# A change to a kernel

A Trainium2 kernel in raw Bass. Each change is traced through the code before it is run; then its result is given, and at the end why.

## The inputs

From the reference program:

~~~python
kernel_name = 'mk_lm_tower_d2_tok_ids256_r4_230e69'
~~~

The reference program's inputs, by name, type and shape:

~~~text
x: int32 [2, 1024]
L0_tok_W: float32 [50257, 64]
L0_attn_Wq: float32 [64, 64]
L0_attn_Wkv: float32 [128, 64]
L0_attn_Wproj: float32 [64, 64]
L0_attn_bproj: float32 [64]
L0_ffn_ln1_w: float32 [64]
L0_ffn_ln2_w: float32 [64]
L0_ffn_wq: float32 [64, 64]
L0_ffn_wk: float32 [32, 64]
L0_ffn_wv: float32 [32, 64]
L0_ffn_wo: float32 [64, 64]
L0_ffn_router_w: float32 [8, 64]
L0_ffn_w1: float32 [8, 170, 64]
L0_ffn_w2: float32 [8, 64, 170]
L0_ffn_w3: float32 [8, 170, 64]
L1_attn_u_w: float32 [192, 64]
L1_attn_u_b: float32 [192]
L1_attn_v_w: float32 [192, 64]
L1_attn_v_b: float32 [192]
L1_attn_o_w: float32 [64, 192]
L1_attn_o_b: float32 [64]
L1_attn_t_w: float32 [64, 64]
L1_attn_t_b: float32 [64]
L1_attn_pos_w: float32 [8, 1]
L1_attn_pos_b: float32 [8]
L1_attn_rpe_lw: float32 [3, 8, 8]
L1_attn_rpe_lb: float32 [3, 8]
L1_attn_out_w: float32 [192, 8]
L1_attn_out_b: float32 [192]
L1_ffn_weight: float32 [64, 64]
L1_ffn_bias: float32 [64]
~~~

## The kernel

This version passes the check below. Parts that the changes do not touch are left out, as marked.

~~~python
from contextlib import ExitStack
import numpy as np
# ... lines 3 to 9 stand in the diff
ACT = mybir.ActivationFunctionType
AXX = mybir.AxisListType.X
P = 128
B, N, C = 2, 1024, 64
NT = N // P
H1 = 8
NH, NKV, HD = 4, 2, 16
NE, HID = 8, 170
NPAIR = NE // 2
# ... lines 19 to 22 left out
L = N // 2
# ... lines 24 to 26 left out
V_TILES = (0, 2, 1, 3, 4, 6, 5, 7)
STREAM_WINDOW = (1, 2, 0)
# ... lines 29 to 35 stand in the diff
EARLY_AF = 5
GR = R + 1
NEG = -1.0e30
NTERM = 6
Q_SLOTS = ((1, 4, 1), (4, 6, 1), (0, 1, 1))
K_SLOTS = ((0, 5, 2), (1, 6, 4), (3, 4, 1))
MROW = HD * NTERM
# ... lines 43 to 50 stand in the diff
SUMMED = ALL_PAIRS - 2
DUOS = {(n, n3): None for n in range(ALL_PAIRS) for n3 in range(3)}
DUOS[4, 1], DUOS[5, 1] = 0, 1
# ... lines 54 to 56 left out
TOP_UNITS = [(0, 0, (0, 1, 2, 3)), (0, 1, (0, 1)), (0, 1, (2, 3)), (1, 1, (0, 1)), (1, 1, (2, 3)), (1, 0, (0, 1, 2, 3))]
# ... lines 58 to 66 left out
ROW_ITEMS = [row_items(c, heads) for _, c, heads in TOP_UNITS]
COL_UNITS = [(0, 0, 0), (0, 0, 1), (0, 1, 0), (0, 1, 1), (1, 1, 0), (1, 1, 1), (1, 0, 0), (1, 0, 1)]
TOP_OF = [0, 0, 1, 2, 3, 4, 5, 5]
COL_STEPS = [(k, j) for k, (_, c, _) in enumerate(COL_UNITS) for j in range(4 * c + 4)]
# ... lines 71 to 84 left out
RING_BANKS = (0, 1, 6)
RING_BESIDE = (2, 2, 2, 2, 2, 3, 0, 3, 1, 3, 2, 2, 3, 1, 3, 1, 2, 2, 3, 1, 3, 3, 2, 1,
               0, 2, 1, 3, 0, 3, 1, 1, 2, 0, 0, 2, 2, 1, 0, 0, 1, 1, 3, 3, 1, 0, 0, 12)
# ... lines 88 to 97 stand in the diff
ORDER = list(RING[:COLS_FROM])
_todo = list(RING[COLS_FROM:])
# ... lines 100 to 111 left out
RING_ORDER = [x for x in ORDER if x[0] not in ("cols", "pv", "norm")]
RING_LAST = {bank: max(n for n in range(len(RING_ORDER)) if RING_BANKS[n % 3] == bank) + 1 for bank in RING_BANKS}
WCOLS = {}
_at = 0
for _n, _w in (("q1", P), ("kv1", 2 * P), ("proj1", P), ("q2", P), ("q2r", P), ("k2", 64), ("k2r", 64), ("v2", 64),
               ("wo2", P), ("v3", 2 * D1), ("u3", 2 * D1), ("o3", 3 * P), ("t3", P), ("w4", P),
               ("bproj", P), ("ub", 2 * D1), ("vb", 2 * D1), ("ob", P), ("tb", P), ("b4", P), ("ln2", P),
               ("ln1", 1), ("mask_c", P), ("mask_k", 16), ("eidx", P), ("enum", P)):
# ... lines 120 to 122 left out
RCOLS = {}
_at = 0
for _n, _w in (("lag", 2 * P), ("ones", P), ("l0", P), ("l1", P), ("l2", P), ("pw", 1), ("pb", 1), ("b0", 1), ("b1", 1),
               ("b2", 1), ("outw", NW * D1), ("alt", NM * 2)):
    RCOLS[_n] = (_at, _at + _w)
    _at += _w
# ... lines 129 to 139 stand in the diff
    shape[dim] = n
    return v.broadcast_to(shape)
def build(nc, idx, emb, pe, wpack, rpack, epack, ident, bfc, rope, tm, tu, tk, out):
    with ExitStack() as ctx:
        def sb(name, shape, dt=F32):
            return ctx.enter_context(nc.sbuf_tensor(name, shape, dt))
        def sem(name):
            return ctx.enter_context(nc.semaphore(name))
        ps = ctx.enter_context(nc.psum_tensor("ps", [P, 8, 512], F32))
# ... lines 149 to 152 left out
        idt = sb("idt", [P, P])
        bfc_s = sb("bfc_s", [P, 4 * P + B * NPAIR * P], BF16)
        arena = sb("arena", [P, 2 * NT * N])
# ... lines 156 to 158 left out
        xc = sb("xc", [P, NT, B, C])
        sq = sb("sq", [P, NT, B, C])
        x1 = sb("x1", [P, NT, B, C])
        xT = sb("xT", [P, N])
        st = sb("st", [P, 12, NT * B])
        rw = sb("rw", [P, 8, NT * B * NE])
        def W(name, lo=0, hi=None):
            a, b = WCOLS[name]
            return w[:, a + lo:(b if hi is None else a + hi)]
        def RP(name):
            a, b = RCOLS[name]
            return rp[:, a:b]
# ... lines 171 to 179 stand in the diff
            a = 3 * P + (b * NPAIR + pr) * P
            return bfc_s[:, a:a + P]
        def plan(region, *parts):
            at, views = 0, []
            for shape, dt in parts:
                cols = int(np.prod(shape)) // (2 if dt == BF16 else 1)
                v = region[:, at:at + cols]
                at += cols
                v = v if dt == F32 else v.bitcast(dt)
                names = ["a", "b", "c", "d"][:len(shape)]
                if len(shape) > 1:
                    v = v.rearrange("p (%s) -> p %s" % (" ".join(names), " ".join(names)),
                                    **dict(zip(names[1:], shape[1:])))
                views.append(v)
# ... lines 194 to 207 stand in the diff
        gt2 = sb("gt2", [P, P])
        af = sb("af", [P, NK, 2, NW, D1])
        afx = sb("afx", [P, 2, NW, D1])
        cbd = sb("cbd", [P, 144])
# ... lines 212 to 214 left out
        mrow = sb("mrow", [48, 2, P], BF16)
        mpc = sb("mpc", [P, 2, 48], BF16)
        wpc = sb("wpc", [P, NT, 3, 32], BF16)
        unused = sb("unused", [1, 16])
# ... lines 219 to 228 stand in the diff
        kr, krest = kr_[:, 0:512], kr_[:, 512:N]
# ... lines 230 to 236 stand in the diff
        def S(name):
            if name not in names:
                names[name] = sem(name)
            return names[name]
        def mm(o, l, r, start=True, stop=True, **kw):
            return nc.tensor.matmul(o, l, r, start=start, stop=stop, **kw)
        block = ctx.enter_context(nc.Block())
        @block.sync
        def _(sp):
            sp.dma_start(idx_s[:], idx).then_inc(ld_idx, 16)
            sp.dma_start(rp[:], rpack).then_inc(ld_rp, 16)
            sp.dma_start(idt[:], ident).then_inc(ld_id, 16)
            sp.dma_start(pe_s[:], pe).then_inc(ld_pe, 16)
            sp.dma_start(w[:], wpack).then_inc(ld_w, 16)
            sp.dma_start(rope_s[:], rope).then_inc(ld_rope, 16)
            for c in range(2):
                sp.dma_start(rope_k[64 * c:64 * c + 64], rope[0:64, :, c * 512:(c + 1) * 512]).then_inc(ld_rope, 16)
            sp.dma_start(bfc_s[:], bfc).then_inc(ld_bf, 16)
            at = 3 * P + B * NPAIR * P
            for b in range(B):
                sp.dma_start(kst[MROW:KROWS, b * NKV:b * NKV + NKV].rearrange("p g t -> p (g t)").rearrange("p (n t) -> p n t", t=P),
                             spread(bfc[0:65:32, at:at + P], 1, NKV * N // P)).then_inc(ld_ones, 16)
            for a, (lo, hi) in enumerate(SLICES):
                sp.wait_ge(gathered[a], 16 * B * (hi - lo))
# ... lines 261 to 271 stand in the diff
                             pieces_q[c][at:at + 16].rearrange("p n t -> p (n t)")).then_inc(S("stacks%d" % done), 16)
            def stack_k(b, c, g, done):
                at = 64 * c + 16 * (b * NKV + g)
                sp.dma_start(kst[0:MROW, b * NKV + g, c * 512:(c + 1) * 512],
                             pieces_k[at:at + 16].rearrange("p n t -> p (n t)")).then_inc(S("stacks%d" % done), 16)
            sp.wait_ge(S("q_pieces"), 1)
            sp.wait_ge(S("copies"), 1)
            stack_q(0, 0, 0, 0)
            stack_q(0, 0, 1, 0)
            sp.wait_ge(S("k_pieces"), 1)
# ... lines 282 to 299 left out
            for m, (b, c, heads) in enumerate(TOP_UNITS):
# ... lines 301 to 303 left out
                lo, n = b * NH + heads[0], len(heads)
# ... lines 305 to 311 left out
        def _(pool):
            def step(ins):
                chain[0] += 1
                ins.then_inc(pool_chain, 1)
                pool.wait_ge(pool_chain, chain[0])
# ... lines 317 to 326 left out
            nc.gpsimd.memset(geo[:], 0.0).then_inc(S("constants"), 1)
            pool.wait_ge(S("constants"), CONSTANTS["geo_zero"])
            nc.gpsimd.memset(geo[:, 0, :, R:R + 1], 2.0).then_inc(S("constants"), 1)
            nc.gpsimd.memset(va1[:, :, P:P + 1], 1.0).then_inc(S("constants"), 1)
            pool.wait_ge(S("qmin"), 1)
# ... lines 332 to 363 stand in the diff
                nc.gpsimd.memset(wpc[:], 0.0).then_inc(S("constants"), 1)
                pool.wait_ge(ld_w, 16)
                bias = W("ub", 0, 4 * D1).rearrange("p (x b c) -> p x b c", x=2, b=B)[0:96, :, 0]
                left = xc[0:96].rearrange("p j b c -> p (j b c)")[:, 0:2 * D1].rearrange("p (x c) -> p x c", x=2)
                pool.wait_ge(S("constants"), CONSTANTS["wpc_zero"])
# ... lines 369 to 375 left out
            def top_pieces(m):
                _, c, heads = TOP_UNITS[m]
# ... lines 378 to 389 left out
            def diagonal(n):
# ... lines 391 to 394 left out
                lo = step_from(n)
# ... lines 396 to 406 left out
                    diagonal(x)
            pool.wait_ge(S("powers"), 1)
# ... lines 409 to 414 stand in the diff
                for pr in range(NPAIR):
                    n = t * NPAIR + pr
# ... lines 417 to 420 left out
                    if pr == 0:
                        nc.gpsimd.tensor_copy(z, zp_[:, n % 2, :]).then_inc(S("zsum"), 1)
# ... lines 423 to 436 left out
                nc.gpsimd.tensor_tensor(dst[:, 0], p1[:, 0], p1[:, 1], ALU.subtract).then_inc(S("part"), 1)
                nc.gpsimd.tensor_tensor(dst[:, 1], p2[:, 0], p2[:, 1], ALU.add).then_inc(S("part"), 1)
# ... lines 439 to 442 left out
        def _(pe):
# ... lines 444 to 458 left out
            def keep_warm(n, bank):
                for _ in range(n):
                    mm(ps[:, bank], ident_b, bfc_s[:, 0:512])
# ... lines 462 to 529 left out
            for x, name in enumerate(("k2", "k2r")):
                for c in range(2):
                    ins = mm(ps[64 * c:64 * c + 64, 6 + x], W(name), xT[:, c * 512:(c + 1) * 512],
                             tile_position=(0, 64 * c), skip_group_check=True)
# ... lines 534 to 561 left out
            def score_rows(m, n):
                b, c, _ = TOP_UNITS[m]
                i, heads, key0, wd, part = ROW_ITEMS[m][n]
                for group in STACKS_OF.get((m, n), ()):
                    pe.wait_ge(S("stacks%d" % group), STACKED[group])
                bank = ring_bank()
# ... lines 568 to 574 left out
            def top_transpose(m):
                n = 12 * len(TOP_UNITS[m][2])
                pe.wait_ge(S("top_pieces"), m + 1)
                bank = ring_bank()
                mm(ps[0:n, bank, 0:P], mpc[:, m % 2, 0:n], ident_b).then_inc(S("ring"), 1)
            def score_cols(n):
# ... lines 581 to 588 left out
                lo, bank = step_from(n), 2 + 2 * (n % 2)
# ... lines 590 to 593 left out
            def weighted(pair):
                k, _ = COL_STEPS[2 * pair]
# ... lines 596 to 603 left out
                for x in range(2):
                    n = 2 * pair + x
                    j = COL_STEPS[n][1]
                    lo = 0 if j == 1 else step_from(n)
                    for y in range(2):
                        g = 2 * x + y
                        ins = mm(ps[32 * g:32 * g + 32, 7, lo:512], va2[:, j, b, hp, :], pt[:, n % PT_SLOTS, y, lo:512],
                                 start=(j < 2), stop=(j >= 4 * c + 2), tile_position=(0, 32 * g))
                ins.then_inc(S("pv"), 1)
# ... lines 613 to 619 stand in the diff
                    for hp in range(2):
                        ins = mm(ps[:, bank, j * P + hp * 64:j * P + hp * 64 + 64], yT[:, (k + hp) % 4, j * P:(j + 1) * P], E("ii"))
                ins.then_inc(S("ring"), 1)
            def token_transposes(c):
                for b in range(B):
                    pe.wait_ge(S("ring_read"), RING_ORDER.index(("y", b, c)) + 1)
                bank = ring_bank()
# ... lines 627 to 646 stand in the diff
                bank = ring_bank()
                for j in range(4):
                    ins = mm(ps[:, bank, j * P:(j + 1) * P], xT[:, (4 * c + j) * P:(4 * c + j + 1) * P], W("wo2"))
                ins.then_inc(S("ring"), 1)
            for at, (kind, x, y) in enumerate(ORDER):
# ... lines 652 to 662 left out
                    y_transposes(x, y)
                elif kind == "yT":
# ... lines 665 to 676 stand in the diff
                b, hf = TILES[t]
                n = u_at[0]
                u_at[0] += 1
                if n < 2:
# ... lines 681 to 694 stand in the diff
                b, hf = TILES[t]
                if n == 0:
                    pe.wait_ge(S("wst"), 1)
# ... lines 698 to 706 stand in the diff
                pr = order[n][1]
                if n >= 2:
                    pe.wait_ge(S("zpair"), n - 1)
                pe.wait_ge(S("gated"), 3 * n + 2)
# ... lines 711 to 714 left out
            def down_rest(n):
                pr = order[n][1]
                for k in range(2):
                    r = k ^ (n % 2)
                    ins = mm(ps[64 * k:64 * k + 64, 5 + n % 2], E("w2r", pr * P + 64 * k, pr * P + 64 * k + 64)[64 * r:64 * r + 64],
                             gh[64 * r:64 * r + 64, n % GSLOTS, 2, :], start=False, stop=True,
                             tile_position=(64 * r, 64 * k), skip_group_check=True)
# ... lines 722 to 730 left out
            def weight_transposes(a, bank):
                pe.wait_ge(S("wpc"), 3 if a == 1 else 6)
                for j in range(4 * a, 4 * a + 4):
                    ins = mm(ps[0:96, bank, (j % 4) * P:(j % 4 + 1) * P], wpc[:, j].rearrange("p q e -> p (q e)"), ident_b)
                ins.then_inc(S("wT"), 1)
            def experts_out(t):
                b, hf = TILES[t]
# ... lines 738 to 744 left out
            def last_experts_out():
                for x in range(3):
# ... lines 747 to 750 left out
                    for j in range(4):
                        z = zp_[:, (SUMMED + x - 1) % 2, j * P:(j + 1) * P] if x else zacc[1][:, j * P:(j + 1) * P]
                        ins = mm(ps[:, 0, j * P + 64:j * P + 128], z, E("ii"), start=(x == 0 and j == 0), stop=x == 2,
                                 skip_group_check=True)
                ins.then_inc(S("moe"), 1)
            order = [(t, pr) for t in range(4) for pr in range(NPAIR)]
            for n, (t, pr) in enumerate(order):
                for n3 in range(3):
                    up(t, pr, n3)
# ... lines 760 to 778 stand in the diff
            transposes(x1, 2, S("n3"), S("T3"))
            def uv(n):
                tile = V_TILES[n] if n < NT else n - NT
                at = (tile // 4) * L + (1 - tile // 2 % 2) * (L // 2) + tile % 2 * P
                bank = 4 + 2 * (n % 2) if n < NT else 6
# ... lines 784 to 860 left out
        def _(act):
            chain = [0]
            def step(ins):
                chain[0] += 1
                ins.then_inc(act_chain, 1)
                act.wait_ge(act_chain, chain[0])
# ... lines 867 to 877 left out
            def next_function(func):
                nc.scalar.activation(unused[:, loads[0]:loads[0] + 1], idt[0:1, 0:1], func)
                loads[0] += 1
            act.wait_ge(ld_id, 16)
            next_function(ACT.Sqrt)
            def first_squares(a):
                lo, hi = SLICES[a]
# ... lines 885 to 942 left out
            def piece(n, value, pcs, slots, part, src):
# ... lines 944 to 966 left out
            nc.scalar.copy(afx[:, 0], af[:, 0, 0]).then_inc(S("af_done"), 1)
            def y_copy(k):
                act.wait_ge(S("pv"), UNIT_END[k] // 2)
                if k >= 4:
                    b, c, _ = COL_UNITS[k - 4]
                    act.wait_ge(S("ring"), RING_ORDER.index(("y", b, c)) + 1)
                nc.scalar.copy(yT[:, k % 4], ps[:, 7]).then_inc(S("yT"), 1)
            act.wait_ge(S("ring_read"), RING_ORDER.index(("top", 0, 0)) + 1)
            act.dma_start(qst[MROW:KROWS, 0, 0:NH], mrow[0:12 * NH, 0]).then_inc(S("top_rows0"), 16)
            for n, (k, j) in enumerate(COL_STEPS):
# ... lines 977 to 984 stand in the diff
                nc.scalar.activation(pt[:, n % PT_SLOTS, :, lo:512], ps[:, bank:bank + 2, lo:512], ACT.Exp,
                                     scale=HD ** -0.5).then_inc(S("exp_done"), 1)
                if n - 4 in UNIT_END[:-1]:
                    y_copy(UNIT_END.index(n - 4))
# ... lines 989 to 998 stand in the diff
            def router_exp(a):
                act.wait_ge(S("lmax"), 2 - a)
                half = slice(64 * a, 64 * a + 64)
                nc.scalar.activation(rw[:, 1, half], rw[:, 0, half], ACT.Exp).then_inc(S("lexp"), 1)
            second_squares(1)
# ... lines 1004 to 1010 stand in the diff
            for n in range(ALL_PAIRS):
                for n3 in range(3):
                    m = 3 * n + n3
                    act.wait_ge(S("up"), m + 1)
# ... lines 1015 to 1027 stand in the diff
                        for d in (2 * DUOS[n, n3], 2 * DUOS[n, n3] + 1):
                            act.wait_ge(S("wbp"), d + 1)
# ... lines 1030 to 1035 stand in the diff
                    nc.scalar.copy(wst[0:96, 512:N], ps[0:96, 6]).then_inc(S("wst"), 1)
            next_function(ACT.Sqrt)
            squares(3, xc, (1, 0))
            act.wait_ge(S("mean_squares"), NORMS["var3"])
            nc.scalar.activation(st[:, 3], st[:, 2], ACT.Sqrt).then_inc(S("roots"), 1)
            next_function(ACT.Silu)
            act.wait_ge(S("T3"), 1)
            nc.scalar.copy(xT[:, 0:L // 2], ps[:, 2, 0:L // 2][:, ::-1]).then_inc(S("xT3_lo"), 1)
            nc.scalar.copy(xT[:, L // 2:L], ps[:, 2, L // 2:L]).then_inc(S("xT3_lo"), 1)
# ... lines 1045 to 1048 left out
            for n in range(2 * NT):
                act.wait_ge(S("uv"), n + 1)
                bank = 4 + 2 * (n % 2) if n < NT else 6
# ... lines 1052 to 1080 left out
        def _(dve):
            V = nc.vector
            chain = [0]
            def step(ins):
                chain[0] += 1
                ins.then_inc(dve_chain, 1)
                dve.wait_ge(dve_chain, chain[0])
# ... lines 1088 to 1099 left out
            def half3(t, a):
                return t[:, 4 * a:4 * a + 4].rearrange("p j b c -> p (j b) c")
            def half2(t, a):
                return t[:, 4 * a:4 * a + 4].rearrange("p j b c -> p (j b c)")
            def halfj(t, a):
                return t[:, 4 * a:4 * a + 4].rearrange("p j b c -> p j (b c)")
            def hst(k, a):
                return st[:, k, 8 * a:8 * a + 8]
# ... lines 1108 to 1147 left out
            def embed(a):
                lo, hi = SLICES[a]
# ... lines 1150 to 1156 left out
            def first_sums(a):
                lo, hi = SLICES[a]
# ... lines 1159 to 1233 left out
            dve.wait_ge(S("roots"), NORMS["std2"])
            step(V.reciprocal(st[:, 4], st[:, 3]))
            step(V.tensor_tensor(st[:, 5], st[:, 4], st[:, 4], ALU.mult))
            step(V.tensor_tensor(st[:, 5], st[:, 5], st[:, 1], ALU.mult))
            V.tensor_scalar(st[:, 5], st[:, 5], 1.0 / C, 1e-6, ALU.mult, ALU.add).then_inc(S("mean_squares"), 1)
            step(V.tensor_tensor(flat3(x1), flat3(xc), per_token(st[:, 4]), ALU.mult))
# ... lines 1240 to 1252 stand in the diff
                V.tensor_tensor(dst, ps[:, banks], tables[0], ALU.mult).then_inc(S("rope_read"), 1)
                dve.wait_ge(S("qk2"), 2 * n + 2)
                V.tensor_tensor(rest, ps[:, banks + 1], tables[1], ALU.mult).then_inc(S("rope_read"), 1)
                dve.wait_ge(S("rope_read"), 2 * n + 2)
                V.tensor_tensor(dst, dst, rest, ALU.add).then_inc(S("rotated"), 1)
            def rest_of(value, x, pcs, slots, rest):
                dve.wait_ge(S("rounded"), value)
                V.tensor_tensor(rest, x, pcs[:, slots[0][0]], ALU.subtract).then_inc(S("rest"), 1)
            def last_piece(value, pcs, slots, rest, done):
                dve.wait_ge(S("rounded"), value)
                V.tensor_tensor(pcs[:, slots[2][0]], rest, pcs[:, slots[1][0]], ALU.subtract).then_inc(done, 1)
            turn(0, 4, qr[:, 0:512], tmp[:, 0:512], [rope_s[:, x, 0:512] for x in range(2)])
            turn(1, 6, kr, krest, [rope_k[:, x] for x in range(2)])
            rest_of(1, qr[:, 0:512], pieces_q0, Q_SLOTS, tmp[:, 0:512])
            rest_of(2, kr, pieces_k, K_SLOTS, krest)
# ... lines 1268 to 1274 stand in the diff
            def reduce_rows(n, m, item):
                i, heads, _, wd, part = ROW_ITEMS[m][item]
                at = heads[0] - TOP_UNITS[m][2][0]
                src = ps[:, RING_BANKS[n % 3], 0:len(heads) * wd].rearrange("p (h t) -> p h t", t=wd)
                V.tensor_reduce(top_view(m, part)[:, at:at + len(heads), i], src, AXX, ALU.max, negate=True).then_inc(S("ring_read"), 1)
            def divide(n, b, c):
                y = ps[:, RING_BANKS[n % 3]].rearrange("p (j h d) -> p j h d", j=4, h=NH)
                at = 16 * (2 * b + c)
# ... lines 1283 to 1285 left out
                V.tensor_tensor(sq[:, 4 * c:4 * c + 4, b, :].rearrange("p j (h d) -> p j h d", d=HD), y[:, :, :, 0:HD],
                                spread(dn, 3, HD), ALU.mult).then_inc(S("ring_read"), 1)
            def norm_sums(a):
# ... lines 1289 to 1306 stand in the diff
                    last_piece(6, pieces_q1, Q_SLOTS, tmp[:, 512:N], S("q_pieces"))
                dve.wait_ge(S("ring"), n + 1)
                if kind == "rows":
                    reduce_rows(n, x, y)
                    if y == len(ROW_ITEMS[x]) - 1 and TOP_UNITS[x][1] == 1:
                        cols = 4 * len(TOP_UNITS[x][2])
                        dve.wait_ge(S("ring_read"), n + 1)
                        V.tensor_tensor(rw[:, x, 16:16 + cols], rw[:, x, 0:cols], rw[:, x, 16:16 + cols],
                                        ALU.min).then_inc(S("top_all"), 1)
                elif kind == "top":
# ... lines 1317 to 1319 left out
                    V.tensor_copy(mrow[0:rows, x % 2], ps[0:rows, bank, 0:P]).then_inc(S("ring_read"), 1)
                elif kind == "y":
                    divide(n, x, y)
                elif kind == "yT":
# ... lines 1324 to 1335 stand in the diff
            each = lambda v: spread(v, 2, NE)
            def logit_rests(a):
                g = slice(8 * a, 8 * a + 8)
                dve.wait_ge(S("logits"), 2 - a)
                step(V.tensor_reduce(st[:, 5, g], lg[:, g], AXX, ALU.max))
                V.tensor_tensor(g3(0)[:, g], lg[:, g], each(st[:, 5, g]), ALU.subtract).then_inc(S("lmax"), 1)
            gates = [0]
            def gate():
                m = gates[0]
                gates[0] += 1
                n, n3 = m // 3, m % 3
# ... lines 1347 to 1349 left out
                V.tensor_tensor(gh[:, n % GSLOTS, n3], ps[:, 2 + m % 3], sil[:, m % 2], ALU.mult).then_inc(S("gated"), 1)
            def to_gate(m):
                while gates[0] <= m:
                    n, n3 = gates[0] // 3, gates[0] % 3
                    gate()
                    if DUOS[n, n3] is not None:
                        weigh(2 * DUOS[n, n3])
                        weigh(2 * DUOS[n, n3] + 1)
            def next_gate():
                to_gate(gates[0])
            def choose(a, beside):
# ... lines 1361 to 1392 left out
                step(V.tensor_tensor(r16, w16, pieces_w[0], ALU.subtract))
                V.tensor_copy(pieces_w[1], r16).then_inc(S("wpc"), 1)
                beside()
# ... lines 1396 to 1410 stand in the diff
            centre(3, S("mean_squares"), add_bank(h, 0, S("moe"), (1, 0)), (1, 0))
            dve.wait_ge(S("roots"), NORMS["std3"])
            step(V.reciprocal(st[:, 4], st[:, 3]))
# ... lines 1414 to 1416 left out
            V.tensor_copy(xT[:, L + L // 2:N], ps[:, 3, L // 2:L]).then_inc(S("xT3_hi"), 1)
# ... lines 1418 to 1448 left out
            for unit in range(NB * NU):
# ... lines 1450 to 1456 left out
                at = 4 * (unit // NU) + unit % NU
# ... lines 1458 to 1516 left out
def kernel(**inputs):
# ... lines 1518 to 1531 left out
    def put(name, m):
        lo, hi = WCOLS[name]
# ... lines 1534 to 1565 left out
    def rput(name, m):
        lo, hi = RCOLS[name]
# ... lines 1568 to 1585 left out
        ow[:, d * GR:d * GR + R, d] = a["L1_attn_out_w"].T
        ow[:, d * GR + R, d] = a["L1_attn_out_b"]
# ... lines 1588 to 1602 stand in the diff
    ep[:, ECOLS["w2m"][0]:ECOLS["w2m"][1]] = w2[:, :, :P].transpose(2, 0, 1).reshape(P, -1)
    t = np.zeros((P, NPAIR, 2, C), f32)
    for pr in range(NPAIR):
# ... lines 1606 to 1632 left out
~~~

## The check

Each version is built for the chip and then run in the instruction-level simulator with its race detector on. The run must end, and the outputs must be finite and agree with the reference within bounds. A version can fail by a data race, a semaphore race, a deadlock, NaN or inf, wrong values, a read of memory that it has not written, or a refusal by the build. The simulator fills memory that was never written with NaN and refuses most reads of bytes that still belong to an earlier tile.

## Change 1, to the kernel above

~~~diff
--- before.py
+++ after.py
@@ -3,7 +3,6 @@
 import concourse.bass as bass
 from concourse import mybir
 F32 = mybir.dt.float32
-F32R = mybir.dt.float32r
 BF16 = mybir.dt.bfloat16
 I32 = mybir.dt.int32
 ALU = mybir.AluOpType
@@ -29,7 +28,7 @@
 NU = L // 2 // P
 NM = L // P
 NK = L // P
-CONSTANTS = {n: i + 1 for i, n in enumerate(("geo_zero", "geo_ones", "va1_ones", "va2_zero", "va2_ones", "wst_zero",
+CONSTANTS = {n: i + 1 for i, n in enumerate(("geo_zero", "geo_ones", "va1_ones", "va2_zero", "va2_ones", "pt_zero", "wst_zero",
                                              "wpc_zero"))}
 NORMS = {"var1": 1, "var2": 2, "msq2": 3, "var2b_hi": 4, "var2b_lo": 5, "var3": 6, "var3b": 7, "var4": 8,
          "std1": 1, "std2": 2, "rms2": 3, "rms2b_hi": 4, "rms2b_lo": 5, "std3": 6, "rms3b": 7, "std4": 8}
@@ -43,8 +42,6 @@
 KROWS = MROW + 3
 TOPK_OFF = float(NE)
 SLICES = ((0, 4), (4, 6), (6, 8))
-E_PART = 1027
-LOW_CUTS = (1048, 1560, 2584)
 LAG = 4
 GSLOTS = LAG + 1
 ALL_PAIRS = 4 * NPAIR
@@ -88,10 +85,11 @@
 PV_BEHIND = (2, 3, 5, 5, 5, 7, 6, 6, 5, 6, 7, 4, 5, 6, 6, 5, 5, 5, 5, 4, 5, 4, 4, 5)
 Y_BESIDE = {36: [("y", 0, 0)], 45: [("y", 0, 1), ("y", 1, 1)], 47: [("yT", 1, 0)]}
 TILES = ((0, 1), (1, 1), (0, 0), (1, 0))
-LOW_NORM_TILE = 10
-LOW_LOGITS_DUO = 0
-LOW_EXP_TILE = 16
-LOW_ROUTE_DUO = 4
+WARM_NORM = 10
+LOW_NORM_TILE = 14
+LOW_LOGITS_TILE = 17
+LOW_EXP_DUO = 2
+LOW_ROUTE_TILE = 29
 STACKED = (48, 48, 64, 32, 64, 64, 64)
 STACKS_OF = {(0, 0): (0,), (0, 6): (1,), (1, 0): (2,), (2, 0): (3,), (3, 0): (5, 6), (5, 0): (4,)}
 SLOT_STACKS = {0: (0, 1, 4), 1: (2, 5), 3: (3, 6)}
@@ -129,11 +127,12 @@
 RTOT = _at
 ECOLS = {}
 _at = 0
-for _n, _w in (("w1", 12 * P), ("w3", 12 * P), ("rt", 8), ("w2m", NE * 64), ("w2r", NPAIR * P), ("ii", 64)):
+for _n, _w in (("w13", 12 * P), ("rt", 8), ("w2m", NE * 64), ("w2r", NPAIR * P), ("ii", 64)):
     ECOLS[_n] = (_at, _at + _w)
     _at += _w
 ETOT = _at
 NSPLIT = ECOLS["rt"][1]
+SHARE = 8208
 def spread(v, dim, n):
     v = v.unsqueeze(dim)
     shape = list(v.shape)
@@ -171,9 +170,9 @@
         def E(name, lo=0, hi=None):
             a, b = ECOLS[name]
             return ew[:, a - NSPLIT + lo:(b if hi is None else a + hi) - NSPLIT]
-        def EP(piece, name, lo, hi):
+        def EX(half, name, lo, hi):
             a = ECOLS[name][0]
-            return piece[:, a + lo:a + hi]
+            return ex[64 * half:64 * half + 64, a + lo:a + hi]
         mask_ts, mask_st, ident_b = bfc_s[:, 0:P], bfc_s[:, P:2 * P], bfc_s[:, 2 * P:3 * P]
         one_rows = bfc_s[0:96, 3 * P + B * NPAIR * P:4 * P + B * NPAIR * P]
         def selw(b, pr):
@@ -194,14 +193,13 @@
             assert at <= region.shape[1], (at, region.shape)
             return views
         qst, kst, yT, pt = plan(arena, ([2, B * NH, 512], BF16), ([B * NKV, N], BF16), ([4, 512], F32), ([PT_SLOTS, 2, 512], F32))
-        _, _, _, pieces_q0, pieces_k, pieces_q1, e_raw = plan(
+        _, _, _, pieces_q0, pieces_k, pieces_q1 = plan(
             arena, ([B * NH, N], BF16), ([B * NKV, N], BF16), ([4, 512], F32),
-            ([NTERM, 512], BF16), ([NTERM, 512], BF16), ([NTERM, 512], BF16), ([NSPLIT], F32))
+            ([NTERM, 512], BF16), ([NTERM, 512], BF16), ([NTERM, 512], BF16))
         pieces_q = (pieces_q0, pieces_q1)
         _, _, rope_s, tm_s = plan(arena, ([B * NH, N], BF16), ([B * NKV, N], BF16), ([2, N], F32), ([2, NM, L], F32))
-        fhl, sil, gh, wb, zp_ = plan(arena, ([NT, B, P], F32), ([2, 512], F32), ([GSLOTS, 3, 512], F32),
+        _, sil, gh, wb, zp_ = plan(arena, ([NT, B, P], F32), ([2, 512], F32), ([GSLOTS, 3, 512], F32),
                                      ([2, 512], F32), ([2, 512], F32))
-        fhl = fhl.rearrange("p j b (q c) -> p j b q c", q=2)
         zacc = (xc[:].rearrange("p j b c -> p (j b c)"), sq[:].rearrange("p j b c -> p (j b c)"))
         us, vs, osp, prd = plan(arena, ([NT, 384], F32), ([NT, 384], F32), ([NB * NK, 2, 384], F32), ([4, 2, 384], F32))
         _, yT3 = plan(arena, ([NT, 384], F32), ([NT, 3, P], F32))
@@ -219,10 +217,8 @@
         powers = sb("powers", [P, 8])
         wst = sb("wst", [P, N], BF16)
         uvb = sb("uvb", [96, 2, D1], BF16)
-        with ExitStack() as experts:
-            e_hi, e_lo, xs = (experts.enter_context(nc.sbuf_tensor(n, sh, F32R)) for n, sh in (
-                ("e_hi", [P, NSPLIT]), ("e_lo", [P, NSPLIT]), ("xs", [P, B, N])))
-        share = sb("share", [P, 2 * NSPLIT + B * N])
+        share = sb("share", [P, SHARE])
+        ex, _, xs = plan(share, ([NSPLIT], F32), ([SHARE - NSPLIT - B * N], F32), ([B, N], F32))
         pe_s, va1, kf1, qf1, qr, kr_, gt, rh, geo = plan(
             share, ([NT, C], F32), ([NT, 132], F32), ([NT, B, C], F32), ([N], F32), ([N], F32), ([N], F32),
             ([2, L], F32), ([4, 2 * P], F32), ([2, NM, 32], F32))
@@ -230,7 +226,7 @@
         veo, vsum, y3, ssum = plan(share, ([2, NB, NU, 384], F32), ([2, NU, 384], F32), ([2, 384], F32), ([2, 2, 384], F32))
         ld_idx, ld_pe, ld_rp, ld_id, ld_w, ld_bf, ld_rope, ld_m, ld_e, ld_u, ld_k = (
             sem(n) for n in ("ld_idx", "ld_pe", "ld_rp", "ld_id", "ld_w", "ld_bf", "ld_rope", "ld_m", "ld_e", "ld_u", "ld_k"))
-        ld_ones = sem("ld_ones")
+        ld_ones, ld_x = sem("ld_ones"), sem("ld_x")
         gathered = [sem("gathered_%d" % a) for a in range(len(SLICES))]
         dve_chain, act_chain, pool_chain = sem("dve_chain"), sem("act_chain"), sem("pool_chain")
         names = {}
@@ -261,11 +257,12 @@
             for s in range(2):
                 sp.dma_start(tm_s[:, s], tm[s]).then_inc(ld_m, 16)
             sp.dma_start(ew[:], epack[:, NSPLIT:ETOT]).then_inc(ld_e, 16)
-            sp.dma_start(e_raw, epack[:, 0:NSPLIT]).then_inc(ld_e, 16)
             for s in range(2):
                 sp.dma_start(tu_s[:, s], tu[s]).then_inc(ld_u, 16)
             for s in range(2):
                 sp.dma_start(tk_s[:, s], tk[s]).then_inc(ld_k, 16)
+            sp.wait_ge(S("ctx1"), 1)
+            sp.dma_start(ex, epack[:, 0:NSPLIT]).then_inc(ld_x, 16)
             def stack_q(b, c, hh, done):
                 at = 16 * (b * NH + hh)
                 sp.dma_start(qst[0:MROW, c, b * NH + hh],
@@ -332,32 +329,16 @@
             nc.gpsimd.memset(va2[:], 0.0).then_inc(S("constants"), 1)
             pool.wait_ge(S("constants"), CONSTANTS["va2_zero"])
             nc.gpsimd.memset(va2[:, :, :, :, HD:HD + 1], 1.0).then_inc(S("constants"), 1)
+            nc.gpsimd.memset(pt[:, 5, :, 0:P], 0.0).then_inc(S("constants"), 1)
             for a, (lo, hi) in enumerate(SLICES):
                 pool.wait_ge(gathered[a], 16 * B * (hi - lo))
-            pool.wait_ge(S("constants"), CONSTANTS["va2_ones"])
+            pool.wait_ge(S("constants"), CONSTANTS["pt_zero"])
             def duplicate(n):
                 pcs, (first, end, by), value = ((pieces_q0, Q_SLOTS[0], 1), (pieces_k, K_SLOTS[0], 2), (pieces_q1, Q_SLOTS[0], 5))[n]
                 pool.wait_ge(S("rounded"), value)
                 nc.gpsimd.tensor_copy(pcs[:, first + by:end:by], spread(pcs[:, first], 1, 2)).then_inc(S("copies"), 1)
-            def split_low(lo, hi):
-                nc.gpsimd.tensor_tensor(e_lo[:, lo:hi], e_raw[:, lo:hi], e_hi[:, lo:hi].bitcast(F32), ALU.subtract).then_inc(S("e_low"), 1)
-            duplicate(0)
-            duplicate(1)
-            pool.wait_ge(S("q_pieces"), 1)
-            pool.wait_ge(S("k_pieces"), 1)
-            pool.wait_ge(S("copies"), 2)
-            pool.wait_ge(S("e_high"), 2)
-            split_low(0, LOW_CUTS[0])
-            duplicate(2)
-            pool.wait_ge(S("e_high"), 3)
-            pool.wait_ge(S("e_low"), 1)
-            split_low(LOW_CUTS[1], LOW_CUTS[2])
-            pool.wait_ge(S("q_pieces"), 2)
-            pool.wait_ge(S("e_low"), 2)
-            split_low(LOW_CUTS[0], LOW_CUTS[1])
-            pool.wait_ge(S("e_low"), 3)
-            pool.wait_ge(S("af_done"), 2 * NK + 2)
-            split_low(LOW_CUTS[2], NSPLIT)
+            for n in range(3):
+                duplicate(n)
             def late_constants():
                 nc.gpsimd.memset(wst[:], 0.0).then_inc(S("constants"), 1)
                 pool.wait_ge(S("constants"), CONSTANTS["wst_zero"])
@@ -409,6 +390,10 @@
             pool.wait_ge(S("mean_squares"), NORMS["var2b_lo"])
             nc.gpsimd.tensor_tensor(st[:, 4, 0:8], st[:, 2, 0:8], powers[:], ALU.pow).then_inc(S("roots"), 1)
             pool.wait_ge(S("roots"), NORMS["rms2b_lo"])
+            low = lambda t: t[:, 0:4].rearrange("p j b c -> p (j b) c")
+            step(nc.gpsimd.tensor_tensor(low(xc), low(x1), spread(st[:, 4, 0:8], 2, C), ALU.mult))
+            nc.gpsimd.tensor_tensor(xc[:, 0:4].rearrange("p j b c -> p j (b c)"), xc[:, 0:4].rearrange("p j b c -> p j (b c)"),
+                                    spread(W("ln2"), 1, 4), ALU.mult).then_inc(S("low_normed"), 1)
             nc.gpsimd.tensor_tensor(h[:], h[:], x1[:], ALU.add).then_inc(S("residual"), 1)
             pool.wait_ge(S("residual"), 1)
             for t, (b, hf) in enumerate(TILES):
@@ -613,7 +598,7 @@
             def y_transposes(b, c):
                 k = COL_UNITS.index((b, c, 0))
                 if k == 0:
-                    pe.wait_ge(ld_e, 32)
+                    pe.wait_ge(ld_e, 16)
                 pe.wait_ge(S("yT"), k + 2)
                 bank = ring_bank()
                 for j in range(4):
@@ -627,20 +612,19 @@
                 for j in range(4):
                     ins = nc.tensor.transpose(ps[:, bank, j * P:(j + 1) * P], sq[:, 4 * c + j].rearrange("p b c -> p (b c)"), idt[:])
                 ins.then_inc(S("ring"), 1)
-            def norm_transposes(a, banks):
-                pe.wait_ge(S("fhl"), 2 if a == 1 else 4)
-                for b in range(B):
-                    for j in range(4 * a, 4 * a + 4):
-                        ins = nc.tensor.transpose(ps[:, banks[b], (j % 4) * P:(j % 4 + 1) * P],
-                                                  fhl[:, j, b].rearrange("p q c -> p (q c)"), idt[:])
-                    ins.then_inc(S("Te"), 1)
+            def norm_transposes(a, b, bank):
+                pe.wait_ge(S(("low_normed", "high_normed")[a]), 1)
+                for j in range(4 * a, 4 * a + 4):
+                    for m in range(2):
+                        ins = mm(ps[64 * m:64 * m + 64, bank, (j % 4) * P:(j % 4 + 1) * P], xc[:, j, b], idt[:],
+                                 tile_position=(0, 64 * m), skip_group_check=True)
+                ins.then_inc(S("Te"), 1)
             def logits(a):
                 pe.wait_ge(S("xs"), 2 if a == 1 else 4)
                 for b in range(B):
                     for j in range(4 * a, 4 * a + 4):
-                        o = ps[:, 7, (j * B + b) * 8:(j * B + b + 1) * 8]
-                        mm(o, xs[:, b, j * P:(j + 1) * P], EP(e_hi, "rt", 0, 8), start=True, stop=False)
-                        ins = mm(o, xs[:, b, j * P:(j + 1) * P], EP(e_lo, "rt", 0, 8), start=False, stop=True)
+                        ins = mm(ps[:, 7, (j * B + b) * 8:(j * B + b + 1) * 8], xs[0:64, b, j * P:(j + 1) * P], EX(0, "rt", 0, 8),
+                                 tile_position=(0, 0))
                 ins.then_inc(S("logits"), 1)
             def out_projection(c):
                 pe.wait_ge(S("ring_read"), RING_ORDER.index(("yT", c, 0)) + 1)
@@ -665,12 +649,13 @@
                     token_transposes(x)
                 elif kind == "norm":
                     pe.wait_ge(S("exp_done"), len(COL_STEPS))
-                    norm_transposes(x, (2, 3))
+                    keep_warm(WARM_NORM, 4)
+                    for b in range(B):
+                        norm_transposes(x, b, 2 + b)
                 else:
                     out_projection(x)
             pe.wait_ge(S("yT"), len(COL_UNITS))
-            pe.wait_ge(S("e_low"), 4)
-            logits(1)
+            pe.wait_ge(ld_x, 16)
             u_at = [0]
             z_at = [0]
             def up(t, pr, n3):
@@ -681,14 +666,13 @@
                     pe.wait_ge(S("ring_read"), RING_LAST[n])
                 if n >= 2:
                     pe.wait_ge(S("silu"), n - 1)
-                rhs = xs[:, b, hf * 512:(hf + 1) * 512]
+                pe.wait_ge(S("xs"), n // 12 + 1)
+                if n >= 3:
+                    pe.wait_ge(S("gated"), n - 2)
                 tile = 3 * pr + n3
-                for m, name in enumerate(("w1", "w3")):
-                    if m == 1 and n >= 3:
-                        pe.wait_ge(S("gated"), n - 2)
-                    o = ps[:, (n % 2, 2 + n % 3)[m]]
-                    mm(o, EP(e_hi, name, tile * P, (tile + 1) * P), rhs, start=True, stop=False)
-                    ins = mm(o, EP(e_lo, name, tile * P, (tile + 1) * P), rhs, start=False, stop=True)
+                for m in range(2):
+                    ins = mm(ps[:, (n % 2, 2 + n % 3)[m]], EX(m, "w13", tile * P, (tile + 1) * P),
+                             xs[64 * m:64 * m + 64, b, hf * 512:(hf + 1) * 512], tile_position=(64 * m, 0), skip_group_check=True)
                 ins.then_inc(S("up"), 1)
             def spread_weights(n):
                 t, pr = order[n]
@@ -698,9 +682,11 @@
                     pe.wait_ge(S("lmax"), 1)
                 else:
                     pe.wait_ge(S("wb"), n)
-                if n == 2 * LOW_LOGITS_DUO + 2:
+                if n == 2:
+                    pe.wait_ge(S("xs"), 4)
+                if n == 4:
                     pe.wait_ge(S("lmax"), 2)
-                if n == 2 * LOW_ROUTE_DUO:
+                if n == 8:
                     pe.wait_ge(S("wst"), 2)
                 mm(ps[:, 7], selw(b, pr), wst[:, hf * 512:(hf + 1) * 512]).then_inc(S("wbp"), 1)
             def down_main(n):
@@ -760,19 +746,25 @@
                     if (n, n3) == (ALL_PAIRS - 1, 2):
                         for early in range(3):
                             experts_out(early)
-                    if 3 * n + n3 == LOW_NORM_TILE:
-                        pe.wait_ge(S("ring_read"), RING_LAST[6])
-                        norm_transposes(0, (5, 6))
+                    m = 3 * n + n3
+                    if m == 0:
+                        logits(1)
+                    if m == LOW_NORM_TILE:
+                        pe.wait_ge(S("wb"), 2)
+                        norm_transposes(0, 0, 7)
+                    if m == LOW_NORM_TILE + 1:
+                        pe.wait_ge(S("xs"), 3)
+                        norm_transposes(0, 1, 7)
+                    if m == LOW_LOGITS_TILE:
+                        pe.wait_ge(S("wb"), 4)
+                        logits(0)
+                    if m == LOW_ROUTE_TILE:
+                        pe.wait_ge(S("wb"), 8)
+                        weight_transposes(0, 7)
                     if DUOS[n, n3] is not None:
-                        if DUOS[n, n3] == LOW_ROUTE_DUO:
-                            pe.wait_ge(S("wb"), 2 * LOW_ROUTE_DUO)
-                            weight_transposes(0, 7)
                         down_duo(DUOS[n, n3])
-                        if DUOS[n, n3] == LOW_LOGITS_DUO:
-                            pe.wait_ge(S("wb"), 2 * LOW_LOGITS_DUO + 2)
-                            logits(0)
                 if n == LAG - 1:
-                    pe.wait_ge(S("xs"), 4)
+                    pe.wait_ge(S("ring_read"), RING_LAST[6])
                     weight_transposes(1, 6)
             last_experts_out()
             keep_warm(22, 6)
@@ -977,8 +969,6 @@
                 act.wait_ge(S("cols"), n + 1)
                 for group in SLOT_STACKS.get(n, ()):
                     act.wait_ge(S("stacks%d" % group), STACKED[group])
-                if n == 4:
-                    act.wait_ge(S("e_low"), 4)
                 if n >= PT_SLOTS:
                     act.wait_ge(S("pv"), (n - PT_SLOTS) // 2 + 1)
                 lo, bank = step_from(n), 2 + 2 * (n % 2)
@@ -989,10 +979,9 @@
             y_copy(len(COL_UNITS) - 2)
             y_copy(len(COL_UNITS) - 1)
             next_function(ACT.Sqrt)
-            def norm_copies(a, banks):
-                for b in range(B):
-                    act.wait_ge(S("Te"), B * (1 - a) + b + 1)
-                    nc.scalar.copy(xs[:, b, a * 512:(a + 1) * 512], ps[:, banks[b]]).then_inc(S("xs"), 1)
+            def norm_copy(a, b, bank):
+                act.wait_ge(S("Te"), B * (1 - a) + b + 1)
+                nc.scalar.copy(xs[:, b, a * 512:(a + 1) * 512], ps[:, bank]).then_inc(S("xs"), 1)
             def second_squares(a):
                 act.wait_ge(S("ring_read"), RING_ORDER.index(("o", a, 0)) + 1)
                 nc.scalar.activation(sq[:, 4 * a:4 * a + 4], x1[:, 4 * a:4 * a + 4], ACT.Square).then_inc(S("squared"), 1)
@@ -1004,7 +993,7 @@
             act.wait_ge(S("mean_squares"), NORMS["var2b_hi"])
             nc.scalar.activation(st[:, 3, 8:16], st[:, 2, 8:16], ACT.Sqrt).then_inc(S("roots"), 1)
             next_function(ACT.Exp)
-            norm_copies(1, (2, 3))
+            norm_copy(1, 0, 2)
             second_squares(0)
             router_exp(1)
             next_function(ACT.Silu)
@@ -1015,13 +1004,9 @@
                     if m >= 2:
                         act.wait_ge(S("gated"), m - 1)
                     nc.scalar.activation(sil[:, m % 2], ps[:, m % 2], ACT.Silu).then_inc(S("silu"), 1)
-                    if m == LOW_NORM_TILE + 1:
-                        norm_copies(0, (5, 6))
-                    if m == LOW_EXP_TILE:
-                        next_function(ACT.Exp)
-                        router_exp(0)
-                        next_function(ACT.Silu)
-                    if DUOS[n, n3] == LOW_ROUTE_DUO:
+                    if m in (LOW_NORM_TILE, LOW_NORM_TILE + 1):
+                        norm_copy(0, m - LOW_NORM_TILE, 7)
+                    if m == LOW_ROUTE_TILE:
                         act.wait_ge(S("wT"), 2)
                         nc.scalar.copy(wst[0:96, 0:512], ps[0:96, 7]).then_inc(S("wst"), 1)
                     if DUOS[n, n3] is not None:
@@ -1030,6 +1015,10 @@
                             if d >= 2:
                                 act.wait_ge(S("zpair"), d - 1)
                             nc.scalar.copy(wb[:, d % 2], ps[:, 7]).then_inc(S("wb"), 1)
+                            if d == 2 * LOW_EXP_DUO:
+                                next_function(ACT.Exp)
+                                router_exp(0)
+                                next_function(ACT.Silu)
                 if n == LAG - 1:
                     act.wait_ge(S("wT"), 1)
                     act.wait_ge(S("constants"), CONSTANTS["wst_zero"])
@@ -1240,13 +1229,7 @@
             dve.wait_ge(S("roots"), NORMS["rms2"])
             step(V.reciprocal(st[:, 7], st[:, 6]))
             scale_rows(sq, x1, 7, S("n2"))
-            def split_experts(part):
-                dve.wait_ge(ld_e, 32)
-                at = slice(part * E_PART, min(NSPLIT, (part + 1) * E_PART))
-                V.tensor_copy(e_hi[:, at], e_raw[:, at]).then_inc(S("e_high"), 1)
-            split_experts(0)
             evac(3, S("T2"), 2, S("xT2_hi"), scale=W("ln1"))
-            split_experts(1)
             dve.wait_ge(ld_rope, 48)
             def turn(n, banks, dst, rest, tables):
                 dve.wait_ge(S("qk2"), 2 * n + 1)
@@ -1268,7 +1251,6 @@
             last_piece(3, pieces_q0, Q_SLOTS, tmp[:, 0:512], S("q_pieces"))
             last_piece(4, pieces_k, K_SLOTS, krest, S("k_pieces"))
             turn(2, 0, qr[:, 512:N], tmp[:, 512:N], [rope_s[:, x, 512:N] for x in range(2)])
-            split_experts(2)
             rest_of(5, qr[:, 512:N], pieces_q1, Q_SLOTS, tmp[:, 512:N])
             def top_view(m, part):
                 return rw[:, m, 16 * part:16 * part + 16].rearrange("p (h i) -> p h i", i=4)
@@ -1289,18 +1271,10 @@
                 square_sums(2, (1, 0)[1 - a:2 - a])
                 V.tensor_scalar(hst(2, a), hst(1, a), 1.0 / C, 1e-6, ALU.mult, ALU.add).then_inc(S("mean_squares"), 1)
             def norm_rows(a):
-                if a == 1:
-                    dve.wait_ge(S("roots"), NORMS["rms2b_hi"])
-                    step(V.reciprocal(hst(4, a), hst(3, a)))
-                else:
-                    dve.wait_ge(S("roots"), NORMS["rms2b_lo"])
+                dve.wait_ge(S("roots"), NORMS["rms2b_hi"])
+                step(V.reciprocal(hst(4, a), hst(3, a)))
                 step(V.tensor_tensor(half3(xc, a), half3(x1, a), spread(hst(4, a), 2, C), ALU.mult))
-                step(V.tensor_tensor(halfj(xc, a), halfj(xc, a), spread(W("ln2"), 1, 4), ALU.mult))
-            def norm_split(a):
-                hi, lo = (fhl[:, 4 * a:4 * a + 4, :, q, :].rearrange("p j b c -> p (j b) c") for q in range(2))
-                V.tensor_copy(hi.bitcast(F32R), half3(xc, a)).then_inc(S("fhl"), 1)
-                dve.wait_ge(S("fhl"), 2 * (1 - a) + 1)
-                V.tensor_tensor(lo, half3(xc, a), hi, ALU.subtract).then_inc(S("fhl"), 1)
+                V.tensor_tensor(halfj(xc, a), halfj(xc, a), spread(W("ln2"), 1, 4), ALU.mult).then_inc(S("high_normed"), 1)
             for n, (kind, x, y) in enumerate(RING_ORDER):
                 bank = RING_BANKS[n % 3]
                 if n == 2:
@@ -1324,12 +1298,14 @@
                     V.tensor_copy(xT[:, x * 512:(x + 1) * 512], ps[:, bank]).then_inc(S("ring_read"), 1)
                     if x == 0:
                         norm_rows(1)
-                        norm_split(1)
                 else:
                     V.tensor_tensor(half2(x1, x), half2(x1, x), ps[:, bank], ALU.add).then_inc(S("ring_read"), 1)
                     if x == 1:
                         norm_sums(1)
             norm_sums(0)
+            dve.wait_ge(S("Te"), 2)
+            dve.wait_ge(S("xs"), 1)
+            V.tensor_copy(xs[:, 1, 512:N], ps[:, 3]).then_inc(S("xs"), 1)
             lg = ps[:, 7, 0:P].rearrange("p (g e) -> p g e", e=NE)
             eidx, enum = (W(k).rearrange("p (g e) -> p g e", e=NE) for k in ("eidx", "enum"))
             g3 = lambda k: rw[:, k].rearrange("p (g e) -> p g e", e=NE)
@@ -1396,15 +1372,11 @@
                 dve.wait_ge(S("wpc"), first + 2)
                 V.tensor_tensor(pieces_w[2], r16, pieces_w[1], ALU.subtract).then_inc(S("wpc"), 1)
             logit_rests(1)
-            to_gate(1)
             dve.wait_ge(S("constants"), CONSTANTS["wpc_zero"])
             choose(1, next_gate)
-            norm_rows(0)
-            next_gate()
-            norm_split(0)
-            to_gate(13)
+            to_gate(LOW_LOGITS_TILE + 1)
             logit_rests(0)
-            to_gate(LOW_EXP_TILE + 2)
+            to_gate(3 * 2 * LOW_EXP_DUO + 8)
             choose(0, next_gate)
             to_gate(3 * ALL_PAIRS - 1)
             dve.wait_ge(S("residual"), 1)
@@ -1588,15 +1560,14 @@
     rput("outw", ow.reshape(P, NW * D1))
     rput("alt", alt)
     ep = np.zeros((P, ETOT), f32)
-    for name, key in (("w1", "L0_ffn_w1"), ("w3", "L0_ffn_w3")):
+    for half, key in enumerate(("L0_ffn_w1", "L0_ffn_w3")):
         src = a[key]
         t = np.zeros((12, P, C), f32)
         for pr in range(NPAIR):
             for k in range(2):
                 t[3 * pr + k] = src[2 * pr + k, :P]
                 t[3 * pr + 2, 64 * (k ^ pr % 2):64 * (k ^ pr % 2) + REM] = src[2 * pr + k, P:]
-        t = t.transpose(2, 0, 1).reshape(C, -1)
-        ep[:, ECOLS[name][0]:ECOLS[name][1]] = np.concatenate([t, t])
+        ep[64 * half:64 * half + 64, ECOLS["w13"][0]:ECOLS["w13"][1]] = t.transpose(2, 0, 1).reshape(C, -1)
     r = a["L0_ffn_router_w"].T
     ep[:, ECOLS["rt"][0]:ECOLS["rt"][1]] = np.concatenate([r, r])
     w2 = a["L0_ffn_w2"]
~~~

### Trace

**Step 1. Hunks in order.**
- Constants: `F32R`, `E_PART`, `LOW_CUTS` go; `pt_zero` becomes value 6 of "constants", `wst_zero` 7, `wpc_zero` 8; low-half tile numbers become 14, 17, duo 2, 29.
- `ECOLS`: one `w13` (w1 rows 0-63, w3 rows 64-127), `NSPLIT` 1544, `SHARE` 8208.
- Views: `ex`, `xs` in `share`; `e_raw`, `fhl` gone.
- SP: `ex` loaded after `ctx1`, on `ld_x`; `ld_e` falls to 16.
- Pool: memset of `pt` slot 5; splits removed; low-half norm into `xc`, "low_normed".
- PE: fp32 norm transposes to banks 2, 3, 7; row-tiled `logits` and `up`; `keep_warm` in bank 4; new placement of the low half.
- ACT: `e_low` wait removed, `norm_copy` singly, `router_exp(0)` after wb copy 4.
- DVE: splits removed, bank 3 copied to `xs`, fewer leading gates.
- Host: new packing.

**Step 2. Space in `share`.** Old size was 2*3080+2048 = 8208, equal to `SHARE`. `xs` sits at 6160..8208, as before. `ex` is 0..1544. Another view has `pe_s` 0..512, `va1` 512..1568, `kf1` from 1568, `qr` 3616..4640, `kr_` 4640..5664. So `ex` covers only `pe_s` and `va1` of that view; the rope data is untouched.

**Step 3. Can the `ex` load overwrite live `va1`?** The load follows `sp.wait_ge(S("ctx1"), 1)`. The increment of `ctx1` is in left-out lines. By name it follows the layer-one context matmuls, the readers of `va1`. Were it incremented several times, value 1 would be too early. No printed line shows that, so it stays a residual risk. Readers of `ex` wait on `ld_x` 16 before `up` and `logits`. One DMA, full count.

**Step 4. Constants and `pt` slot 5.** Arena offsets: `pt` starts at 8192, slot 5 is 13312..14336. `tm_s` ends at 12288 and `pieces_q1` at 12800, so the memset of columns 0:128 hits no printed view in use. The old `e_raw` load used these bytes too. `weighted` reads from 0 when j == 1; step 5 is (unit 1, j 1), and exp writes only from `step_from`. Those columns formerly held `e_raw`; now they are zero, written before the pool's wait on `pt_zero`. Issue order of memsets matches 1..6. The removed `e_low` wait at n == 4 guarded only `e_raw` bytes; pieces remain guarded by `SLOT_STACKS`.

**Step 5. High half.** PE: "high_normed" 1, transposes of b=0 to bank 2 (Te 1), b=1 to bank 3 (Te 2). ACT copies bank 2, xs 1. DVE waits Te 2 and xs 1, copies bank 3, xs 2. Two engines increment `xs`, but the second waits for the first. `up` 0 writes banks 0 and 2 after xs 1. `up` 1 writes bank 3: is xs 2 guaranteed? At m == 0, `logits(1)` waits xs 2 before it. Bank 4 warm-up follows `exp_done` of all steps. Bank 7 follows `yT` 8.

**Step 6. xs values for tiles.** `n // 12 + 1` gives 1, 2, 3, 4 for (0,1), (1,1), (0,0), (1,0). ACT's low copies give 3 for b=0 and 4 for b=1; all match.

**Step 7. Bank 7 sequence.** Duo 0 is at m = 13. At 14 PE waits wb 2, then transposes (Te 3); ACT's copy gives xs 3. At 15 PE waits xs 3, Te 4, xs 4. Duo 1 at 16: `spread_weights(2)` waits xs 4. At 17 PE waits wb 4, then `logits(0)`. `spread_weights(4)` waits lmax 2. Every overwrite follows its reader.

**Step 8. Do DVE and PE wait in a circle?** `logit_rests(1)` needs only `up` 0 and xs 2. `to_gate(18)` needs `up` 18, behind `logits(0)`, which needs no later gate. `router_exp(0)` needs lmax 2, given after gate 18. The place of duo 2 is left out; it holds pairs 4 and 5. `to_gate(20)` lets ACT reach tile 22, so any duo position from 19 to 22 serves. Position 18 would stall in `weigh(4)`, but the offset formula `3 * 2 * LOW_EXP_DUO + 8` fits 19.

**Step 9. `choose(0, next_gate)` against tile 29.** PE stops at 29 for wpc 6, so gates up to 29 can be made. After gate 20 that leaves nine `beside` calls. The body is partly hidden, but the old order bounds it: gates 0 and 1, k calls, one more gate, then `norm_split(0)`, needed by PE at tile 10. Thus k+2 ≤ 10, k ≤ 8. Gate 28 at most is required. `choose(1)` now reaches gate 7 at most, under the 11 available. `wb` 8 before 29 needs duo 3 earlier; regular spacing from duo 2 gives 25.

**Step 10. PE now reads `xc` late: does the pool's `zacc[0]` overwrite it?** Pool copies z from zpair 1, around tile 13, while PE reads `xc[:, 0:4]` at 14 and 15. `xc` has 1024 columns. `last_experts_out` uses `zacc[1]` columns 0:512 for tile (1,0), which fits `zacc[b]` at half hf. Then t=0 takes columns 512:1024 of `xc`, whose readers ended at Te 2, and the low half is first written for t=2, pair 8, long after Te 4. The choosing line is hidden, yet four tiles kept until the last `experts_out` calls need four disjoint halves.

**Step 11. Pool norm.** `st[:, 4, 0:8]` is waited through roots rms2b_lo, the first product goes through `step`, the second increments "low_normed". `x1` low is complete before var2b_lo. All operands are in SBUF, legal for GpSimd. `W("ln2")` was covered by `ld_w`. `norm_rows(1)` writes the other half.

**Step 12. Matmul legality and values.** `up` uses K=64 at rows 0 and 64 with outputs in different banks (n%2 and 2+n%3). The Trainium skill warns only of different row tiles writing one bank. `norm_transposes` writes partitions 64m, matching its column tile. Nothing accumulates there, so start flags clearing a bank's bits lose nothing. w1 feeds Silu, w3 the gate, as packed. Plain fp32 replaces the split. `weight_transposes(1, 6)` regains a `RING_LAST[6]` wait.

**Step 13. Weighing.** No fault follows from printed lines. The riskiest accesses are the `ex` load over `va1`, held by the `ctx1` wait, and bank 3, closed by `logits(1)` waiting xs 2. The forecast is a pass, with hidden `ctx1` and duo positions as the doubt.

Verdict before the run: it passes the check (chance of passing: 80 in 100).

### Result

The version passed the check. It also gave the right result on a Trainium2 chip.

## Why change 1 passed

A near version read memory that it had not written, or went out of bounds:

~~~text
RuntimeError: Attempt to read data for sbuf tensor arena (id: 12) accessed memory that's partially uninitialized
~~~

From that version to this one:

~~~diff
--- before.py
+++ after.py
@@ -29,5 +29,5 @@
 NM = L // P
 NK = L // P
-CONSTANTS = {n: i + 1 for i, n in enumerate(("geo_zero", "geo_ones", "va1_ones", "va2_zero", "va2_ones", "wst_zero",
+CONSTANTS = {n: i + 1 for i, n in enumerate(("geo_zero", "geo_ones", "va1_ones", "va2_zero", "va2_ones", "pt_zero", "wst_zero",
                                              "wpc_zero"))}
 NORMS = {"var1": 1, "var2": 2, "msq2": 3, "var2b_hi": 4, "var2b_lo": 5, "var3": 6, "var3b": 7, "var4": 8,
@@ -330,7 +330,8 @@
             pool.wait_ge(S("constants"), CONSTANTS["va2_zero"])
             nc.gpsimd.memset(va2[:, :, :, :, HD:HD + 1], 1.0).then_inc(S("constants"), 1)
+            nc.gpsimd.memset(pt[:, 5, :, 0:P], 0.0).then_inc(S("constants"), 1)
             for a, (lo, hi) in enumerate(SLICES):
                 pool.wait_ge(gathered[a], 16 * B * (hi - lo))
-            pool.wait_ge(S("constants"), CONSTANTS["va2_ones"])
+            pool.wait_ge(S("constants"), CONSTANTS["pt_zero"])
             def duplicate(n):
                 pcs, (first, end, by), value = ((pieces_q0, Q_SLOTS[0], 1), (pieces_k, K_SLOTS[0], 2), (pieces_q1, Q_SLOTS[0], 5))[n]
~~~

The weakest place is `pt` slot 5. `COL_STEPS[5]` is unit 1, j 1. There `weighted` uses `lo = 0 if j == 1 else step_from(n)`, so it reads columns 0:512 of the slot, while exp writes only `lo:512` with `lo` from `step_from(n)`.

Slot 5 occupies arena columns 13312..14336. The passing kernel before the change loaded `e_raw` (3080 columns) over 12800..15880, and that DMA happened to initialise the slot. Change 1 removes `e_raw`; `tm_s` ends at 12288 and `pieces_q1` at 12800, so no printed writer is left for the first 128 columns. Step 1, the same case in slot 1 (9216..10240), still lies under `tm_s`.

The new `memset(pt[:, 5, :, 0:P], 0.0)` covers both halves, and `pool.wait_ge(S("constants"), CONSTANTS["pt_zero"])` holds Pool until it is complete.

The near version lacks exactly this memset and its count. Its message names `arena` as "partially uninitialized", which fits a slot written only from `lo` on. The message names no instruction; the reader is likely the `weighted` matmul, or `diagonal`, whose body is left out. The deciding rule, that most reads of never-written bytes are refused, is the check's and is confirmed by the message for this read.

The trace in hindsight. The forecast was right. Step 4 decided it: it placed slot 5 at 13312..14336, saw that `weighted` reads from column 0 at step 5, and named the lost `e_raw` contents and the zeros that replace them. The step 3 doubt about `ctx1` and the step 8 doubt about duo 2 rested on left-out lines; the pass shows no race and no deadlock from either. Step 9's spacing of duo 3 and step 10's choice of `zacc` halves were inferences from partly hidden code, which the pass also supports.

To carry over. When a change removes a load from an overlaid region, check whether another view reads bytes there that only that load had initialised, especially where a read starts at 0 and its producer writes only from a later column.
